# A change to a kernel

A Trainium2 kernel in raw Bass. Each change is traced through the code before it is run; then its result is given, and at the end why.

## The inputs

From the reference program:

~~~python
kernel_name = 'mk_adaln_d1_jaxref_r8_d32ec3'
_drawn_inputs = setup_inputs
def setup_inputs(seed: int=0):
    np.random.seed(seed)
    _w = jnp.asarray
    def _L0_attn_setup():
        import jax, jax.numpy as jnp
        import numpy as np
        DIM = 128
        NUM_HEADS = 16
        DIM_HEAD = 64
        INNER = NUM_HEADS * DIM_HEAD
        def rotate_half(t):
            x1, x2 = jnp.split(t, 2, axis=-1)
            return jnp.concatenate([-x2, x1], axis=-1)
        def rope_pos(n, d, dtype=jnp.float32):
            inv_freq = 1.0 / 10000.0 ** (jnp.arange(0, d, 2, dtype=jnp.float32) / d)
            freqs = jnp.arange(n, dtype=jnp.float32)[:, None] * inv_freq[None, :]
            return jnp.concatenate([freqs, freqs], axis=-1).astype(dtype)
        def apply_rope(pos, t):
            return t * jnp.cos(pos) + rotate_half(t) * jnp.sin(pos)
        key = jax.random.key(seed)
        k1, k2, k3, k4 = jax.random.split(key, 4)
        b, n = (2, 256)
        x = jax.random.normal(k1, (b, n, DIM), dtype=jnp.float32)
        s = DIM ** (-0.5)
        Wq = jax.random.normal(k2, (DIM, INNER), dtype=jnp.float32) * s
        Wkv = jax.random.normal(k3, (DIM, 2 * DIM_HEAD), dtype=jnp.float32) * s
        Wo = jax.random.normal(k4, (INNER, DIM), dtype=jnp.float32) * INNER ** (-0.5)
        return {'x': x, 'Wq': Wq, 'Wkv': Wkv, 'Wo': Wo}
    _L0_attn_in = _L0_attn_setup()
    def _L0_ffn_setup():
        import jax, jax.numpy as jnp
        import numpy as np
        TOP_K = 2
        N_EXPERTS = 8
        key = jax.random.key(seed)
        k1, k2, k3, k4 = jax.random.split(key, 4)
        B, C, L, O, E = (8, 512, 128, 128, N_EXPERTS)
        scale = 1.0 / np.sqrt(L)
        return {'x': jax.random.normal(k1, (B, C, L), dtype=jnp.float32), 'gate_w': jax.random.normal(k2, (E, L), dtype=jnp.float32) * scale, 'expert_w': jax.random.normal(k3, (E, O, L), dtype=jnp.float32) * scale, 'expert_b': jax.random.normal(k4, (E, O), dtype=jnp.float32) * scale}
    _L0_ffn_in = _L0_ffn_setup()
    _L0_c = _w((lambda *s: np.random.randn(*s).astype(np.float32) * 0.05)(2, 128))
    _L0_wmod = _w((lambda *s: np.random.randn(*s).astype(np.float32) * 0.05)(128, 6 * 128) * 128 ** (-0.5))
    _d = {'L0_attn_x': _L0_attn_in['x'], 'L0_attn_Wq': _L0_attn_in['Wq'], 'L0_attn_Wkv': _L0_attn_in['Wkv'], 'L0_attn_Wo': _L0_attn_in['Wo'], 'L0_ffn_gate_w': _L0_ffn_in['gate_w'], 'L0_ffn_expert_w': _L0_ffn_in['expert_w'], 'L0_ffn_expert_b': _L0_ffn_in['expert_b'], 'L0_c': _L0_c, 'L0_wmod': _L0_wmod}
    _x0 = _d['L0_attn_x']
    _d['L0_attn_x'] = jax.random.normal(jax.random.fold_in(jax.random.key(seed), 1), (2, 1024, 128), dtype=_x0.dtype)
    del _x0
    return _d
def setup_inputs(seed=0):
    import zlib
    import numpy as np
    out = dict(_drawn_inputs(seed))
    spreads = {}
    factors = {'L0_ffn_expert_b': 6.066}
    for name, (base, spread) in spreads.items():
        noise = np.random.default_rng([zlib.crc32(name.encode()), seed]).standard_normal(out[name].shape)
        drawn = base * np.exp(spread * noise) if base else spread * noise
        out[name] = jnp.asarray(drawn.astype(out[name].dtype))
    for name, factor in factors.items():
        out[name] = (out[name] * factor).astype(out[name].dtype)
    return out
~~~

## The kernel

This version passes the check below. Parts that the changes do not touch are left out, as marked.

~~~python
import numpy as np
import concourse.bass as bass
from concourse import mybir
from contextlib import ExitStack
B, N, DIM = 2, 1024, 128
HEADS, DH = 16, 64
HALF = DH // 2
EXPERTS, TOPK = 8, 2
T = 128
TILES = N // T
PAIRS = HEADS // 2
STEPS = PAIRS * B
TOTAL = TILES * STEPS
BANK = 512
SCALE = float(DH) ** -0.5
EPS = 1e-5
MASKED = 3.0e38
SA, CA, GA, SB, CB, GB = range(6)
LOOPS = ((2, 8), (10, 14))
def blocks(j):
    return j + 1
def uses(j):
    return 1 if blocks(j) <= 4 else 2
def stages(j, step):
    table = {
        0: [("kv", j + 1)],
        1: [("wo", j - 1), ("comb_T", j - 2)],
        8: [("norm1_T", j + 2), ("bias", j - 2)],
        9: [("norm2_T", j - 1), ("k_T", j + 1)],
        14: [("router", j - 1)],
    }
    return [(name, t) for name, t in table.get(step, []) if 0 <= t < TILES]
HEAD = [("norm1_T", 0), ("kv", 0), ("q_first", 0), ("q_second", 0), ("k_T", 0), ("norm1_T", 1)]
TAIL = [("comb_T", TILES - 2), ("bias", TILES - 2), ("ffn0", TILES - 2), ("ffn1", TILES - 2),
        ("norm2_T", TILES - 1), ("router", TILES - 1),
        ("comb_T", TILES - 1), ("bias", TILES - 1), ("ffn0", TILES - 1), ("ffn1", TILES - 1)]
FILLS = {"norm1_T": (1, 0), "kv": (0, 1), "q_first": (1, 1), "q_second": (1, 1), "k_T": (1, 0),
# ... lines 38 to 42 left out
    def stage(name, t):
        nonlocal a, b
        at_stage[name, t] = (a, b)
        a, b = a + FILLS[name][0], b + FILLS[name][1]
# ... lines 47 to 49 left out
        for step in range(STEPS):
# ... lines 51 to 57 left out
AT_STEP, AT_STAGE = ledger()
RSTD = {(1, 0): 1, (1, 1): 2}
# ... lines 60 to 65 left out
def bank_counts(j, step):
    if isinstance(step, tuple):
        step, first = step
        a, b = AT_STEP[j, first]
        return (step - first) * uses(j) + a, (step - first) * uses(j) + b
    return AT_STEP[j, step]
def plan(j):
    steps, at = [], 0
    for first, end in LOOPS:
        steps += list(range(at, first)) + [(first, end)]
        at = end
    return steps + list(range(at, STEPS))
def score_chunks(j):
    width = blocks(j) * T
    if width % BANK == T and width > BANK:
        return T, [(0, BANK - T), (BANK - T, width)]
    return 0, [(c, min(c + BANK, width)) for c in range(0, width, BANK)]
def build(nc, x, wq, wkv, wo, gate, expert_w, expert_b, c_t, wmod,
          cos_q, sin_q, cos_k, sin_k, ident, mask, out):
    f32, f32r, bf16, u32 = mybir.dt.float32, mybir.dt.float32r, mybir.dt.bfloat16, mybir.dt.uint32
    ALU, ACT, AX = mybir.AluOpType, mybir.ActivationFunctionType, mybir.AxisListType
    ctx = ExitStack()
    with ctx:
        def sb(name, shape, dt=f32):
            return ctx.enter_context(nc.sbuf_tensor(name, shape, dt))
        def bank(name, shape):
            return ctx.enter_context(nc.psum_tensor(name, shape, f32))
        def sem(name):
            return ctx.enter_context(nc.semaphore(name))
# ... lines 95 to 123 left out
        mean_var2 = sb("mean_var2", [T, B, 2])
        var_eps2 = sb("var_eps2", [T, B])
        rstd2 = sb("rstd2", [T, B])
# ... lines 127 to 142 left out
        P = [sb(f"P{i}", [T, N]) for i in range(2)]
        PT = [[sb(f"PT{i}{h}", [T, N]) for h in range(2)] for i in range(2)]
# ... lines 145 to 165 left out
        S = [bank(f"S{h}", [T, N]) for h in range(2)]
# ... lines 167 to 170 left out
        o_out, o_query, o_expert, o_recip = (o_ps[:, i * T:(i + 1) * T] for i in range(4))
        def halves_swapped(columns):
            (pitch, parts), (_, n) = columns.ap
            return bass.AP(tensor=columns.tensor, offset=columns.offset + HALF,
                           ap=[[pitch, parts], [DH, n // DH], [-HALF, 2], [1, HALF]])
# ... lines 176 to 211 left out
        y_added = sem("y_added")
# ... lines 213 to 218 left out
        def _(sp):
# ... lines 220 to 233 left out
            def feed(j, hp, b, s):
                if not (isinstance(s, int) and s < 2):
                    sp.wait_ge(q_turned, s - 1)
                sp.dma_start(q_feed[b][:].bitcast(f32).rearrange("p h d -> p (h d)"),
                             q_split[:, j % 2, b].bitcast(f32).rearrange("p n h s d -> p (n h s d)")
                             [:, bass.ds(hp * 4 * DH, 4 * DH)]).then_inc(q_fed[b], 16)
            def store(t):
                for b in range(B):
                    sp.wait_ge(out_ready, B * t + b + 1)
                    sp.dma_start(out[b, t * T:(t + 1) * T, :], out_sb[b][:]).then_inc(stored, 16)
            for j in range(TILES):
                if j == 0:
                    sp.wait_ge(wide_ready, 2)
                else:
                    sp.wait_ge(q_ready, (j - 1) * STEPS + 2)
                for b in range(B):
                    feed(j, 0, b, j * STEPS + b)
                if j >= 1:
                    sp.wait_ge(q_ready, (j - 1) * STEPS + PAIRS)
                with sp.Fori(1, PAIRS // 2) as hp:
                    for b in range(B):
# ... lines 255 to 257 left out
                else:
                    sp.wait_ge(q_ready, j * STEPS)
                if j >= 3:
                    store(j - 3)
# ... lines 262 to 268 left out
        def _(pe):
            def fill(free, count):
                pe.wait_ge(free, count)
            def queries(s, b):
                pe.wait_ge(q_fed[b], s * 8 + (16 - 8 * b))
                if not (isinstance(s, int) and s < 1):
                    pe.wait_ge(qT_ready, s)
                turned = q_ps[:].bitcast(f32r)
                nc.tensor.transpose(turned[:, 0:T], q_feed[b][:, 0, :], ident_r[:])
                nc.tensor.transpose(turned[:, T:2 * T], q_feed[b][:, 1, :], ident_r[:]).then_inc(q_turned, 1)
            def qk(j, s, b, h):
                if h == 0:
                    pe.wait_ge(qT_ready, s + 1)
                if not (isinstance(s, int) and s < 1):
                    pe.wait_ge(probs[h], s)
                width = blocks(j) * T
                at, pieces = score_chunks(j)
                for c0, c1 in pieces:
                    nc.tensor.matmul(S[h][:, at + c0:at + c1], qT[b][:, h, :], k_stack[:, 0, b, c0:c1],
                                     start=True, stop=False)
                    nc.tensor.matmul(S[h][:, at + c0:at + c1], qT[b][:, h, :], k_stack[:, 1, b, c0:c1],
                                     start=False, stop=(c1 < width))
                nc.tensor.matmul(S[h][:, at + width - T:at + width], ident_bf[:], mask_bf[:],
                                 start=False, stop=True).then_inc(scores[h], 1)
            def turn_probs(j, s, step, h):
# ... lines 294 to 296 left out
                if uses(j) == 1:
                    chunks = [((bankA, bankB)[h], (fullA, fullB)[h], (freeA, freeB)[h], (a, b)[h], 0, nb)]
                else:
                    chunks = [(bankA, fullA, freeA, a + h, 0, 4), (bankB, fullB, freeB, b + h, 4, nb)]
                for bank_, full, free, count, k0, k1 in chunks:
# ... lines 302 to 306 left out
            def side_work(j, s, hp, b, last_in_bank):
                if not (isinstance(s, int) and s < 1):
                    if isinstance(s, int) and s == 1:
                        pe.wait_ge(rope_parts, 1)
                    else:
                        pe.wait_ge(o_free, s - 1)
                if j + 1 < TILES:
                    ins = nc.tensor.matmul(o_query, h1T[:, (j + 1) % 2, b, :], wq_sb[:, bass.ds(hp * 2 * DH, 2 * DH)],
                                           start=True, stop=True)
                    if last_in_bank:
                        ins.then_inc(o_full, 1)
                if j >= 2:
                    nc.tensor.matmul(o_expert, h2T[:, j % 2, b, :], we_sb[:, bass.ds(hp * DIM, DIM)],
                                     start=True, stop=True)
            def pv(j, s, step, b):
# ... lines 322 to 333 left out
            def stage(name, t):
# ... lines 335 to 348 left out
                elif name in ("q_first", "q_second"):
                    c = int(name == "q_second")
                    for i, (bank_, full, free, count) in enumerate(((bankA, fullA, freeA, a), (bankB, fullB, freeB, b))):
                        fill(free, count)
# ... lines 353 to 363 left out
                elif name == "wo":
                    pe.wait_ge(o_free, (t + 1) * STEPS)
                    fill(freeA, a)
                    for i in range(B):
                        for hp in range(PAIRS):
                            last = nc.tensor.matmul(bankA[:, i * DIM:(i + 1) * DIM], oT[t % 2][:, i, hp, :],
                                                    wo_sb[:, hp, :], start=(hp == 0), stop=(hp == PAIRS - 1))
                    last.then_inc(fullA, 1)
                elif name == "norm2_T":
# ... lines 373 to 398 left out
                elif name in ("ffn0", "ffn1"):
                    i = int(name[3])
                    for bank_, full, free, count, c in ((bankA, fullA, freeA, a, 0), (bankB, fullB, freeB, b, 1)):
                        fill(free, count)
                        nc.tensor.matmul(bank_[:], h2T[:, t % 2, i, :], we_sb[:, c * BANK:(c + 1) * BANK],
                                         start=True, stop=True).then_inc(full, 1)
            def one_step(j, step, at, hp, b, prev, nxt):
                s = step + j * STEPS
                if not (isinstance(s, int) and s + 2 >= TOTAL):
                    queries(s + 2, b)
                for h in range(2):
                    if nxt is not None:
                        qk(nxt, s + 1, 1 - b, h)
                    turn_probs(j, s, at, h)
                side_work(j, s, hp, b, prev is None)
                if prev is not None:
                    pv(prev[0], s - 1, prev[1], 1 - b)
            pe.wait_ge(silu_ready, 1)
            for n, m in enumerate((SA, CA, SB, CB)):
# ... lines 418 to 436 left out
            for j in range(TILES):
                for step in plan(j):
                    if isinstance(step, tuple):
                        with pe.Fori(step[0] // 2, step[1] // 2) as hp:
                            for b in range(B):
                                at = hp * 2 + b
                                one_step(j, at, (at, step[0]), hp, b, (j, (at - 1, step[0])), j)
                        continue
                    prev = (j, step - 1) if step else ((j - 1, STEPS - 1) if j else None)
                    nxt = j if step < STEPS - 1 else (j + 1 if j + 1 < TILES else None)
                    if step == STEPS - 1 and nxt is not None:
                        pe.wait_ge(freeA, AT_STAGE["k_T", nxt][0] + 1)
                    one_step(j, step, step, step // 2, step % 2, prev, nxt)
                    if step == 0 and j == 1:
                        pe.wait_ge(loaded["late"], 64)
                    for name, t in stages(j, step):
                        stage(name, t)
            for h in range(2):
                pe.wait_ge(probs[h], TOTAL)
            pe.wait_ge(o_free, TOTAL - 1)
            for i in range(B):
                for hp in range(PAIRS - i):
                    last = nc.tensor.matmul(S[i][:, 0:DIM], oT[(TILES - 1) % 2][:, i, hp, :], wo_sb[:, hp, :],
                                            start=(hp == 0), stop=(i == 0 and hp == PAIRS - 1))
            pv(TILES - 1, TOTAL - 1, STEPS - 1, 1)
            pe.wait_ge(o_free, TOTAL)
            nc.tensor.matmul(S[1][:, 0:DIM], oT[(TILES - 1) % 2][:, 1, PAIRS - 1, :], wo_sb[:, PAIRS - 1, :],
                             start=False, stop=True).then_inc(wo_last, 1)
            for name, t in TAIL:
                stage(name, t)
        @block.scalar
        def _(act):
# ... lines 469 to 473 left out
            def turn_queries(s, b):
                act.wait_ge(q_turned, s + 1)
                nc.scalar.copy(qT[b][:].rearrange("p h t -> p (h t)"), q_ps[:, 0:2 * T]).then_inc(qT_ready, 1)
            def keep_probs(j, s, at, b, h):
                a, _ = bank_counts(j, at)
                if uses(j) == 1 and h == 1:
                    return
                cols = min(blocks(j), 4) * T
                act.wait_ge(fullA, a + (h + 1))
                if not (isinstance(s, int) and s < 2):
                    act.wait_ge(o_full, s)
                nc.scalar.copy(PT[b][h][:, 0:cols], bankA[:, 0:cols]).then_inc(freeA, 1)
            def exponential(j, s, b, h, turned):
                act.wait_ge(least_ready[h], s + 1)
                if turned is not None:
                    act.wait_ge(*turned)
                width, at = blocks(j) * T, score_chunks(j)[0]
                nc.scalar.activation(P[h][:, 0:width], S[h][:, at:at + width], ACT.Exp,
                                     bias=least[:, h:h + 1], scale=-1.0,
                                     accum_out=sums[b][:, h:h + 1]).then_inc(probs[h], 1)
            def one_step(j, step, at, b, nxt):
                s = step + j * STEPS
                if not (isinstance(s, int) and s + 2 >= TOTAL):
                    turn_queries(s + 2, b)
                a, bb = bank_counts(j, at)
                for h in range(2):
                    keep_probs(j, s, at, b, h)
                    if nxt is not None:
                        if uses(j) == 1:
                            turned = ((fullA, a + 1), (fullB, bb + 1))[h]
                        else:
                            turned = (fullB, bb + (h + 1))
                        if not (isinstance(s, int) and s < 1):
                            act.wait_ge(recips_ready, s)
                        exponential(nxt, s + 1, 1 - b, h, turned)
            def stage(name, t):
                a, b = AT_STAGE[name, t]
                if name == "norm1_T":
                    act.wait_ge(fullA, a + 1)
                    if t == 0:
                        act.wait_ge(freeA, 1)
                    for i in range(B):
                        last = nc.scalar.activation(h1T[:, t % 2, i, :], bankA[:, i * T:(i + 1) * T], ACT.Identity,
                                                    bias=mod_cols[:, 0, i:i + 1], scale=mod_cols[:, 1, i:i + 1])
                    last.then_inc(freeA, 1)
                elif name == "norm2_T":
                    act.wait_ge(fullB, b + 1)
                    for i in range(B):
                        last = nc.scalar.activation(h2T[:, t % 2, i, :], bankB[:, i * T:(i + 1) * T], ACT.Identity,
                                                    bias=mod_cols[:, 2, i:i + 1], scale=mod_cols[:, 3, i:i + 1])
                    last.then_inc(freeB, 1)
                elif name in ("q_first", "q_second"):
                    c = int(name == "q_second")
                    for i in range(B):
                        act.wait_ge(wide_sum, 2 * c + i + 1)
                        nc.scalar.copy(q_split[:, 0, i, 4 * c:4 * c + 4, :, 0, :].rearrange("p n h d -> p (n h) d"),
                                       wide_cos[:, i]).then_inc(wide_high, 1)
                elif name == "k_T":
                    act.wait_ge(fullA, a + 1)
                    nc.scalar.copy(k_stack[:, :, :, t * T:(t + 1) * T],
                                   bankA[:].rearrange("p (s b t) -> p s b t", s=2, b=B)).then_inc(freeA, 1)
                elif name == "router":
                    act.wait_ge(sorted_ready, t + 1)
                    for i in range(B):
                        last = nc.scalar.activation(e_sorted[:, i, :], sorted_l[:, i, :], ACT.Exp,
                                                    bias=neg_top[:, i:i + 1], accum_out=e_sum[:, i:i + 1])
                    last.then_inc(router_exp, 1)
# ... lines 541 to 550 left out
            for h in range(2):
                exponential(0, 0, 0, h, None)
            for j in range(TILES):
                for step in plan(j):
                    if isinstance(step, tuple):
                        with act.Fori(step[0] // 2, step[1] // 2) as hp:
                            for b in range(B):
                                one_step(j, hp * 2 + b, (hp * 2 + b, step[0]), b, j)
                        continue
                    nxt = j if step < STEPS - 1 else (j + 1 if j + 1 < TILES else None)
                    one_step(j, step, step, step % 2, nxt)
                    for name, t in stages(j, step):
                        stage(name, t)
# ... lines 564 to 566 left out
        def _(dve):
            links = [0]
            def link(ins):
                links[0] += 1
                ins.then_inc(dve_link, 1)
                dve.wait_ge(dve_link, links[0])
            def smallest(j, s, h):
                dve.wait_ge(scores[h], s + 1)
                width, at = blocks(j) * T, score_chunks(j)[0]
                nc.vector.tensor_reduce(least[:, h:h + 1], S[h][:, at:at + width], AX.X, ALU.min)\
                    .then_inc(least_ready[h], 1)
            def keep_probs(j, s, at, b, h):
                _, bc = bank_counts(j, at)
                if uses(j) == 1 and h == 0:
                    return
                first = 0 if uses(j) == 1 else 4
                cols = (blocks(j) - first) * T
                dve.wait_ge(fullB, bc + 1 if uses(j) == 1 else bc + (h + 1))
                if not (isinstance(s, int) and s < 2):
                    dve.wait_ge(o_full, s)
                nc.vector.tensor_copy(PT[b][h][:, first * T:first * T + cols], bankB[:, 0:cols]).then_inc(freeB, 1)
            def reciprocals(s, b):
                dve.wait_ge(probs[1], s + 1)
                if not (isinstance(s, int) and s < 2):
                    dve.wait_ge(rows_ready, s - 1)
                nc.vector.reciprocal(recips[b][:], sums[b][:]).then_inc(recips_ready, 1)
            def keep_output(j, s, hp, b):
                nc.vector.tensor_copy(recip_cols[:], o_recip).then_inc(cols_ready, 1)
                dve.wait_ge(cols_ready, s + 1)
                nc.vector.tensor_tensor(oT[j % 2][:, b].rearrange("p h t -> p (h t)")[:, bass.ds(hp * T, T)],
                                        o_out, recip_cols[:], ALU.mult).then_inc(o_free, 1)
            def expert(j, step, hp, b):
                weight = comb[:, b, bass.ds(hp, 1)]
                if isinstance(step, int) and step < 2:
                    ins = nc.vector.tensor_scalar(y[b][:], o_expert, weight, None, ALU.mult)
                else:
                    dve.wait_ge(y_added, step + ((j - 2) * STEPS - 1))
                    ins = nc.vector.scalar_tensor_tensor(out=y[b][:], in0=o_expert, scalar=weight, in1=y[b][:],
                                                         op0=ALU.mult, op1=ALU.add)
                ins.then_inc(y_added, 1)
            def one_step(j, step, at, hp, b, nxt, prev, prev_hp):
                s = step + j * STEPS
                for h in range(2):
                    if nxt is not None:
                        smallest(nxt, s + 1, h)
                    keep_probs(j, s, at, b, h)
                reciprocals(s, b)
                dve.wait_ge(o_full, s + 1)
                if j + 1 < TILES:
                    if not (isinstance(s, int) and s < 2):
                        dve.wait_ge(q_ready, s - 1)
                    rope(o_query, rope_cos[:, b], rope_sin[:, b], cosq_sb[:, j + 1, :], sinq_sb[:, j + 1, :], 2)\
                        .then_inc(rope_parts, 1)
                if j >= 2:
                    expert(j, step, hp, b)
                if prev is not None:
                    keep_output(prev, s - 1, prev_hp, 1 - b)
            def norm_stats(tiles, stats_, mean_var_):
                for i in range(B):
                    last = nc.vector.bn_stats(stats_[:, i, :], tiles[:, i, :])
                link(last)
                for i in range(B):
                    last = nc.vector.bn_aggr(mean_var_[:, i, :], stats_[:, i, :])
                last.then_inc(stats_ready, 1)
            def normalise(tiles, dst, mean_var_, rstd_, ready):
                for i in range(B):
                    last = nc.vector.tensor_scalar(dst[:, i, :], tiles[:, i, :], mean_var_[:, i, 0:1],
                                                   rstd_[:, i:i + 1], ALU.subtract, ALU.mult)
                last.then_inc(ready, 1)
            def norm1_stats(t):
                if t < TILES:
                    norm_stats(x_sb[:, :, t, :], stats, mean_var)
            def norm1(t):
                if t < TILES:
                    dve.wait_ge(rstd_ready, RSTD[1, t])
                    if t >= 1:
                        dve.wait_ge(fullA, AT_STAGE["norm1_T", t - 1][0] + 1)
                    normalise(x_sb[:, :, t, :], normed1, mean_var, rstd, normed1_ready)
            def norm2_stats(t):
                dve.wait_ge(x1_ready, t + 1)
                norm_stats(x_sb[:, :, t, :], stats2, mean_var2)
            def norm2(t):
                dve.wait_ge(rstd_ready, RSTD[2, t])
                normalise(x_sb[:, :, t, :], normed2, mean_var2, rstd2, normed2_ready)
            def rope(columns, dst_cos, dst_sin, cos, sin, heads):
                nc.vector.tensor_tensor(dst_cos, columns.rearrange("p (h d) -> p h d", d=DH),
                                        cos.unsqueeze(1).to_broadcast([T, heads, DH]), ALU.mult)
                return nc.vector.tensor_tensor(
                    dst_sin.rearrange("p h (x d) -> p h x d", x=2), halves_swapped(columns),
                    sin.rearrange("p (x d) -> p x d", x=2).unsqueeze(1).to_broadcast([T, heads, 2, HALF]), ALU.mult)
            def stage(name, t):
                a, b = AT_STAGE[name, t]
# ... lines 659 to 668 left out
                elif name in ("q_first", "q_second"):
                    c = int(name == "q_second")
                    def low(i):
                        dve.wait_ge(wide_high, 2 * c + i + 1)
                        heads = q_split[:, 0, i, 4 * c:4 * c + 4]
                        nc.vector.tensor_tensor(heads[:, :, :, 1, :].rearrange("p n h d -> p (n h) d"), wide_cos[:, i],
                                                heads[:, :, :, 0, :].rearrange("p n h d -> p (n h) d").bitcast(f32),
                                                ALU.subtract).then_inc(wide_ready, 1)
# ... lines 677 to 681 left out
                            .then_inc(free, 1)
                    for i in range(B):
                        low(i)
                elif name == "wo":
                    dve.wait_ge(fullA, a + 1)
                    nc.vector.tensor_tensor(attn[:], bankA[:, 0:B * DIM].rearrange("p (b d) -> p b d", b=B),
                                            gates[:, 0], ALU.mult).then_inc(freeA, 1)
                elif name == "router":
                    dve.wait_ge(fullA, a + 1)
                    nc.vector.tensor_copy(logits[:], bankA[:, 0:B * EXPERTS].rearrange("p (b e) -> p b e", b=B))\
                        .then_inc(freeA, 1)
                    dve.wait_ge(freeA, a + 1)
                    for i in range(B):
                        last = nc.vector.max(sorted_l[:, i, :], logits[:, i, :])
                    link(last)
                    nc.vector.tensor_scalar(neg_top[:], sorted_l[:, :, 0], -1.0, None, ALU.mult).then_inc(sorted_ready, 1)
                    for i in range(B):
                        last = nc.vector.max_index(top_idx[:, i, :], sorted_l[:, i, :], logits[:, i, :])
                    link(last)
                    link(nc.vector.tensor_copy(top_idx_f[:], top_idx[:]))
                elif name == "comb_T":
                    dve.wait_ge(fullB, b + 1)
                    nc.vector.tensor_copy(combT[:], bankB[0:EXPERTS, 0:B * T].rearrange("p (b t) -> p b t", b=B))\
                        .then_inc(freeB, 1)
                elif name == "bias":
                    dve.wait_ge(fullA, a + 1)
                    if t < TILES - 2:
                        dve.wait_ge(y_added, t * STEPS + 2)
                        for i in range(B):
                            last = nc.vector.tensor_tensor(y[i][:], y[i][:], bankA[:, i * DIM:(i + 1) * DIM], ALU.add)
                    else:
                        for i in range(B):
                            last = nc.vector.tensor_copy(y[i][:], bankA[:, i * DIM:(i + 1) * DIM])
                    last.then_inc(freeA, 1)
                    dve.wait_ge(freeA, a + 1)
                elif name in ("ffn0", "ffn1"):
                    i = int(name[3])
                    for bank_, full, free, count, c in ((bankA, fullA, freeA, a, 0), (bankB, fullB, freeB, b, 1)):
                        dve.wait_ge(full, count + 1)
                        for e in range(4):
                            ins = nc.vector.scalar_tensor_tensor(
                                out=y[i][:], in0=bank_[:, e * DIM:(e + 1) * DIM],
                                scalar=comb[:, i, 4 * c + e:4 * c + e + 1], in1=y[i][:],
                                op0=ALU.mult, op1=ALU.add)
                            if e == 3:
                                ins.then_inc(free, 1)
                                dve.wait_ge(free, count + 1)
                            else:
                                link(ins)
                    gate_y(t, i)
            def gate_y(t, i):
                if t >= 1:
                    dve.wait_ge(out_ready, B * (t - 1) + i + 1)
                nc.vector.tensor_tensor(y_gated[i][:], y[i][:], gates[:, 1, i, :], ALU.mult).then_inc(y_ready, 1)
            def combine_weights(t):
                dve.wait_ge(router_exp, t + 1)
                link(nc.vector.reciprocal(e_rec[:], e_sum[:]))
                link(nc.vector.tensor_tensor(top_w[:], e_sorted[:, :, 0:TOPK],
                                             e_rec[:].unsqueeze(2).to_broadcast([T, B, TOPK]), ALU.mult))
                for i in range(B):
                    for k in range(TOPK):
                        last = nc.vector.tensor_scalar(comb_k[:, i, k, :], iota_sb[:], top_idx_f[:, i, k:k + 1],
                                                       top_w[:, i, k:k + 1], ALU.is_equal, ALU.mult)
                link(last)
                if t >= 1:
                    dve.wait_ge(y_ready, B * t)
                    dve.wait_ge(fullB, AT_STAGE["comb_T", t - 1][1] + 1)
                nc.vector.tensor_tensor(comb[:], comb_k[:, :, 0, :], comb_k[:, :, 1, :], ALU.add).then_inc(comb_ready, 1)
                dve.wait_ge(comb_ready, t + 1)
            dve.wait_ge(loaded["x0"], 16 * B)
# ... lines 752 to 754 left out
            link(nc.vector.reciprocal(silu[:, 0, :], silu[:, 1, :]))
            link(nc.vector.tensor_tensor(silu[:, 2, :], silu[:, 0, :], c_sb[:], ALU.mult))
            nc.vector.tensor_copy(silu_rows[:], silu[:, 2, :].unsqueeze(2).to_broadcast([DIM, B, T])).then_inc(silu_ready, 1)
            norm1(0)
            dve.wait_ge(fullA, 1)
            cols = bankA[:, 0:4 * B].rearrange("p (m b) -> p m b", b=B)
            nc.vector.tensor_copy(mod_cols[:, 0:4:2, :], cols[:, 0:4:2, :])
            nc.vector.tensor_scalar_add(mod_cols[:, 1:4:2, :], cols[:, 1:4:2, :], 1.0).then_inc(freeA, 1)
            dve.wait_ge(fullB, 1)
            nc.vector.tensor_copy(gate_tmp[:, 2, :], bankB[:]).then_inc(freeB, 1)
            dve.wait_ge(loaded["tables"], 64)
            norm1_stats(1)
            for name, t in HEAD:
                if (name, t) == ("norm1_T", 1):
                    norm1(1)
                stage(name, t)
            for h in range(2):
                smallest(0, 0, h)
            def gate_rows():
                g = gate_tmp[:, 2, :]
                link(nc.vector.tensor_scalar(gate_tmp[:, 0, :], g, -1.0, None, ALU.mult))
                link(nc.vector.tensor_tensor(gate_tmp[:, 1, :], g, gate_tmp[:, 0, :], ALU.max))
                nc.vector.tensor_scalar(gate_tmp[:, 1, :], gate_tmp[:, 1, :], 0.25, None, ALU.max)
                link(nc.vector.tensor_scalar(gate_tmp[:, 0, :], g, 0.0, 2.0, ALU.is_ge, ALU.mult))
                link(nc.vector.tensor_scalar(gate_tmp[:, 0, :], gate_tmp[:, 0, :], -1.0, None, ALU.add))
                link(nc.vector.tensor_tensor(gates[:].rearrange("p g b d -> p (g b d)"), gate_tmp[:, 0, :],
                                             gate_tmp[:, 1, :], ALU.mult))
            for j in range(TILES):
                for step in plan(j):
                    if isinstance(step, tuple):
                        with dve.Fori(step[0] // 2, step[1] // 2) as hp:
                            for b in range(B):
                                one_step(j, hp * 2 + b, (hp * 2 + b, step[0]), hp, b, j, j, hp - (1 - b))
                        if step[1] == 8 and j >= 1:
                            norm2_stats(j - 1)
                        continue
                    prev = j if step else (j - 1 if j else None)
                    prev_hp = (step - 1) // 2 if step else PAIRS - 1
                    nxt = j if step < STEPS - 1 else (j + 1 if j + 1 < TILES else None)
                    one_step(j, step, step, step // 2, step % 2, nxt, prev, prev_hp)
                    if step == 0 and j == 0:
                        gate_rows()
                        dve.wait_ge(loaded["x1"], 16 * B)
                        dve.wait_ge(consts_ready, 1)
                    if step == 8 and j >= 1:
                        norm2(j - 1)
                    for name, t in stages(j, step):
                        stage(name, t)
                    if step == 0:
                        norm1_stats(j + 2)
                    if step == 1:
                        norm1(j + 2)
                    if step == STEPS - 1 and j >= 2:
                        dve.wait_ge(y_added, (j - 1) * STEPS)
                        for i in range(B):
                            gate_y(j - 2, i)
                    if step == STEPS - 1 and j >= 1:
                        combine_weights(j - 1)
            dve.wait_ge(o_full, TOTAL + 1)
            keep_output(TILES - 1, TOTAL - 1, PAIRS - 1, 1)
            stage("comb_T", TILES - 2)
            stage("bias", TILES - 2)
            dve.wait_ge(wo_last, 1)
            for i in range(B):
                last = nc.vector.tensor_tensor(attn[:, i, :], S[i][:, 0:DIM], gates[:, 0, i, :], ALU.mult)
            last.then_inc(attn_last, 1)
            stage("ffn0", TILES - 2)
            norm2_stats(TILES - 1)
            norm2(TILES - 1)
            for name, t in TAIL[3:]:
                if (name, t) == ("comb_T", TILES - 1):
                    combine_weights(t)
                stage(name, t)
        @block.gpsimd
        def _(pool):
            links = [0]
            def link(ins):
                links[0] += 1
                ins.then_inc(pool_link, 1)
                pool.wait_ge(pool_link, links[0])
            def inverse_deviation(count, mean_var_, var_eps_, rstd_):
                pool.wait_ge(stats_ready, count)
                link(nc.gpsimd.tensor_scalar(var_eps_[:], mean_var_[:, :, 1], EPS, None, ALU.add))
                nc.gpsimd.tensor_tensor(rstd_[:], var_eps_[:], minus_half[:], ALU.pow).then_inc(rstd_ready, 1)
            def keys(t):
                pool.wait_ge(freeB, AT_STAGE["kv", t][1] + 1)
                if t >= 1:
                    pool.wait_ge(fullA, AT_STAGE["k_T", t - 1][0] + 1)
                link(nc.gpsimd.tensor_tensor(k_cos[:], k_cos[:], k_sin[:], ALU.add))
                nc.gpsimd.tensor_copy(k_split[:, :, 2, :], k_cos[:])
                link(nc.gpsimd.tensor_copy(k_split[:, :, 0, :], k_cos[:]))
                nc.gpsimd.tensor_tensor(k_split[:, :, 1, :], k_cos[:], k_split[:, :, 0, :].bitcast(f32),
                                        ALU.subtract).then_inc(k_ready, 1)
            def wide_queries(c):
                for i in range(B):
                    a, b = AT_STAGE[("q_first", "q_second")[c], 0]
                    pool.wait_ge((freeA, freeB)[i], (a, b)[i] + 1)
                    nc.gpsimd.tensor_tensor(wide_cos[:, i], wide_cos[:, i], wide_sin[:, i], ALU.add).then_inc(wide_sum, 1)
            def query_pair(j, step, hp, b):
                n = step + (j * STEPS + 1)
                pool.wait_ge(rope_parts, n)
                nc.gpsimd.tensor_tensor(rope_cos[:, b], rope_cos[:, b], rope_sin[:, b], ALU.add).then_inc(rope_sum, 1)
                pair = q_split[:, (j + 1) % 2, b, bass.ds(hp, 1)]
                pool.wait_ge(rope_sum, n)
                nc.gpsimd.tensor_copy(pair[:, :, :, 0, :], rope_cos[:, b].unsqueeze(1)).then_inc(rope_high, 1)
                pool.wait_ge(rope_high, n)
                nc.gpsimd.tensor_tensor(pair[:, :, :, 1, :], rope_cos[:, b].unsqueeze(1),
                                        pair[:, :, :, 0, :].bitcast(f32), ALU.subtract).then_inc(q_ready, 1)
            def rows(s, b):
                pool.wait_ge(recips_ready, s + 1)
                if not (isinstance(s, int) and s < 2):
                    pool.wait_ge(o_full, s)
                nc.gpsimd.tensor_tensor(recip_rows[b][:], recips[b][:].unsqueeze(2).to_broadcast([T, 2, DH]),
                                        ones[:], ALU.mult).then_inc(rows_ready, 1)
            def residual(t):
                if t == TILES - 1:
                    pool.wait_ge(attn_last, 1)
                else:
                    pool.wait_ge(freeA, AT_STAGE["wo", t][0] + 1)
                nc.gpsimd.tensor_tensor(x_sb[:, :, t, :], x_sb[:, :, t, :], attn[:], ALU.add).then_inc(x1_ready, 1)
            def result(t, i):
                pool.wait_ge(y_ready, B * t + i + 1)
                if t >= 1:
                    pool.wait_ge(stored, 16 * B * t)
                nc.gpsimd.tensor_tensor(out_sb[i][:], y_gated[i][:], x_sb[:, i, t, :], ALU.add).then_inc(out_ready, 1)
            nc.gpsimd.memset(minus_half[:], -0.5)
            link(nc.gpsimd.memset(ones[:], 1.0))
            nc.gpsimd.iota(iota_sb[:], pattern=[[1, EXPERTS]], base=0, channel_multiplier=0,
                           allow_small_or_imprecise_dtypes=True).then_inc(consts_ready, 1)
            inverse_deviation(RSTD[1, 0], mean_var, var_eps, rstd)
            inverse_deviation(RSTD[1, 1], mean_var, var_eps, rstd)
            keys(0)
            wide_queries(0)
            wide_queries(1)
            for j in range(TILES):
                if 1 <= j < TILES - 1:
                    pool.wait_ge(q_turned, j * STEPS)
                for step in plan(j):
                    if isinstance(step, tuple):
                        with pool.Fori(step[0] // 2, step[1] // 2) as hp:
                            for b in range(B):
                                rows(hp * 2 + (j * STEPS + b), b)
                                if j + 1 < TILES:
                                    query_pair(j, hp * 2 + b, hp, b)
                        continue
                    rows(j * STEPS + step, step % 2)
                    if j + 1 < TILES:
                        query_pair(j, step, step // 2, step % 2)
                    if step == 0 and j + 1 < TILES:
                        keys(j + 1)
                    if step == 0 and j + 2 < TILES:
                        inverse_deviation(RSTD[1, j + 2], mean_var, var_eps, rstd)
                    if step == 1 and j >= 1:
                        residual(j - 1)
                    if step == 8 and j >= 1:
                        inverse_deviation(RSTD[2, j - 1], mean_var2, var_eps2, rstd2)
                    if step == STEPS - 1 and j >= 2:
                        for i in range(B):
                            result(j - 2, i)
            residual(TILES - 1)
            inverse_deviation(RSTD[2, TILES - 1], mean_var2, var_eps2, rstd2)
            for t in (TILES - 2, TILES - 1):
                for i in range(B):
                    result(t, i)
def rope_tables():
    inv_freq = (1.0 / np.power(np.float32(10000.0), np.arange(0, DH, 2, dtype=np.float32) / np.float32(DH))).astype(np.float32)
    freqs = np.arange(N, dtype=np.float32)[:, None] * inv_freq[None, :]
    cos = np.cos(np.concatenate([freqs, freqs], axis=1)).astype(np.float32)
    sin = np.sin(np.concatenate([-freqs, freqs], axis=1)).astype(np.float32)
    s = np.float32(-SCALE)
    return cos * s, sin * s, cos, sin
def kernel(L0_attn_x, L0_attn_Wq, L0_attn_Wkv, L0_attn_Wo, L0_ffn_gate_w, L0_ffn_expert_w, L0_ffn_expert_b,
           L0_c, L0_wmod):
    import concourse.bacc as bacc
    from concourse.bass_utils import run_bass_kernel_spmd
    cos_q, sin_q, cos_k, sin_k = rope_tables()
    later = np.arange(T)[None, :] > np.arange(T)[:, None]
    arrays = {
        "x": L0_attn_x, "wq": L0_attn_Wq, "wkv": L0_attn_Wkv, "wo": L0_attn_Wo,
        "gate": np.transpose(L0_ffn_gate_w),
        "expert_w": np.transpose(L0_ffn_expert_w, (2, 0, 1)).reshape(DIM, EXPERTS * DIM),
        "expert_b": L0_ffn_expert_b, "c_t": np.transpose(L0_c), "wmod": L0_wmod,
        "cos_q": cos_q, "sin_q": sin_q, "cos_k": cos_k, "sin_k": sin_k,
        "ident": np.eye(T, dtype=np.float32),
        "mask": np.where(later, np.float32(MASKED), np.float32(0.0)),
    }
    arrays = {k: np.ascontiguousarray(v) for k, v in arrays.items()}
    nc = bacc.Bacc("TRN2", target_bir_lowering=False, num_devices=1)
    aps = [nc.dram_tensor(f"{k}_dram", v.shape, mybir.dt.from_np(v.dtype), kind="ExternalInput").ap()
           for k, v in arrays.items()]
    out = nc.dram_tensor("out_dram", (B, N, DIM), mybir.dt.float32, kind="ExternalOutput").ap()
    build(nc, *aps, out)
    r = run_bass_kernel_spmd(nc, [{f"{k}_dram": v for k, v in arrays.items()}], core_ids=[0])
    return r.results[0]["out_dram"]
~~~

## The check

Each version is built for the chip and then run in the instruction-level simulator with its race detector on. The run must end, and the outputs must be finite and agree with the reference within bounds. A version can fail by a data race, a semaphore race, a deadlock, NaN or inf, wrong values, a read of memory that it has not written, or a refusal by the build. The simulator fills memory that was never written with NaN and refuses most reads of bytes that still belong to an earlier tile. The race detector takes semaphore waits and drains, with what follows from them, as order. Queue order serves between TensorE's matmuls and transposes, except in the row-tile case below; on another engine it does not order a compute instruction's write after an earlier compute instruction's read, whatever the distance. It also counts as data races, when nothing orders them, two engines on one PSUM bank and 32-partition quadrant, reads included; two matmuls from different row tiles of one tiling mode into one bank and quadrant; and two Pool instructions in which different Q7 cores both read or both write the same 16 partitions, the cores being counted from each operand's start partition. A wait on an engine's compute instruction covers its earlier compute instructions. Most reads of SBUF or PSUM bytes last written under another tensor's name are refused, padding included.

## Change 1, to the kernel above

~~~diff
--- before.py
+++ after.py
@@ -604,13 +604,17 @@
                     ins = nc.vector.scalar_tensor_tensor(out=y[b][:], in0=o_expert, scalar=weight, in1=y[b][:],
                                                          op0=ALU.mult, op1=ALU.add)
                 ins.then_inc(y_added, 1)
-            def one_step(j, step, at, hp, b, nxt, prev, prev_hp):
+            def one_step(j, step, at, b, nxt, before):
                 s = step + j * STEPS
                 for h in range(2):
                     if nxt is not None:
                         smallest(nxt, s + 1, h)
                     keep_probs(j, s, at, b, h)
+                    if h == 0 and before is not None:
+                        outputs(*before)
                 reciprocals(s, b)
+            def outputs(j, step, hp, b, prev, prev_hp):
+                s = step + j * STEPS
                 dve.wait_ge(o_full, s + 1)
                 if j + 1 < TILES:
                     if not (isinstance(s, int) and s < 2):
@@ -779,19 +783,32 @@
                 link(nc.vector.tensor_scalar(gate_tmp[:, 0, :], gate_tmp[:, 0, :], -1.0, None, ALU.add))
                 link(nc.vector.tensor_tensor(gates[:].rearrange("p g b d -> p (g b d)"), gate_tmp[:, 0, :],
                                              gate_tmp[:, 1, :], ALU.mult))
+            def step_before(s):
+                if s == 0:
+                    return None
+                j, step = divmod(s - 1, STEPS)
+                prev = divmod(s - 2, STEPS) if s >= 2 else (None, 0)
+                return j, step, step // 2, step % 2, prev[0], prev[1] // 2
             for j in range(TILES):
                 for step in plan(j):
                     if isinstance(step, tuple):
                         with dve.Fori(step[0] // 2, step[1] // 2) as hp:
                             for b in range(B):
-                                one_step(j, hp * 2 + b, (hp * 2 + b, step[0]), hp, b, j, j, hp - (1 - b))
-                        if step[1] == 8 and j >= 1:
-                            norm2_stats(j - 1)
+                                one_step(j, hp * 2 + b, (hp * 2 + b, step[0]), b, j,
+                                         (j, hp * 2 + (b - 1), hp - (1 - b), 1 - b, j, hp - 1))
+                        if step[1] == 8:
+                            norm1(j + 2)
+                            if j >= 1:
+                                norm2_stats(j - 1)
                         continue
-                    prev = j if step else (j - 1 if j else None)
-                    prev_hp = (step - 1) // 2 if step else PAIRS - 1
                     nxt = j if step < STEPS - 1 else (j + 1 if j + 1 < TILES else None)
-                    one_step(j, step, step, step // 2, step % 2, nxt, prev, prev_hp)
+                    one_step(j, step, step, step % 2, nxt, step_before(j * STEPS + step))
+                    if step == 0 and j >= 3:
+                        dve.wait_ge(y_added, (j - 2) * STEPS)
+                        for i in range(B):
+                            gate_y(j - 3, i)
+                    if step == 0 and j >= 2:
+                        combine_weights(j - 2)
                     if step == 0 and j == 0:
                         gate_rows()
                         dve.wait_ge(loaded["x1"], 16 * B)
@@ -802,14 +819,11 @@
                         stage(name, t)
                     if step == 0:
                         norm1_stats(j + 2)
-                    if step == 1:
-                        norm1(j + 2)
-                    if step == STEPS - 1 and j >= 2:
-                        dve.wait_ge(y_added, (j - 1) * STEPS)
-                        for i in range(B):
-                            gate_y(j - 2, i)
-                    if step == STEPS - 1 and j >= 1:
-                        combine_weights(j - 1)
+            outputs(*step_before(TOTAL))
+            dve.wait_ge(y_added, (TILES - 2) * STEPS)
+            for i in range(B):
+                gate_y(TILES - 3, i)
+            combine_weights(TILES - 2)
             dve.wait_ge(o_full, TOTAL + 1)
             keep_output(TILES - 1, TOTAL - 1, PAIRS - 1, 1)
             stage("comb_T", TILES - 2)
@@ -908,9 +922,11 @@
                         residual(j - 1)
                     if step == 8 and j >= 1:
                         inverse_deviation(RSTD[2, j - 1], mean_var2, var_eps2, rstd2)
-                    if step == STEPS - 1 and j >= 2:
+                    if step == 0 and j >= 3:
                         for i in range(B):
-                            result(j - 2, i)
+                            result(j - 3, i)
+            for i in range(B):
+                result(TILES - 3, i)
             residual(TILES - 1)
             inverse_deviation(RSTD[2, TILES - 1], mean_var2, var_eps2, rstd2)
             for t in (TILES - 2, TILES - 1):
~~~

### Trace

1. The hunks in order.
 - DVE `one_step` is split. `outputs(...)` (rope, expert, keep_output) now belongs to the previous step and runs after `keep_probs` of h=0. It touches the `o_ps` bank, `y`, `oT`, `recip_cols`, and `o_full`, `rope_parts`, `y_added`, `cols_ready`, `o_free`.
 - `step_before` and new loop arguments are added. `norm1(j + 2)` moves from after step 1 to after loop (2,8).
 - `gate_y` and `combine_weights` move from step 15 of one tile to step 0 of the next. They touch `y_gated`, `comb`, `comb_ready`, `y_ready`.
 - After the loop, DVE adds the last `outputs`, `gate_y(5)` and `combine_weights(6)`.
 - Pool `result(j - 3)` runs at step 0, with `result(5)` after the loop.

2. Indices of the static calls. `step_before(0)` gives None. For s=1 it gives (0,0,0,0,None,0), so no keep_output. For s=2 it gives (0,1,0,1,0,0), so keep_output(0, 0, 0, 0). For s=128 it gives (7,15,7,1,7,7). All agree with the old prev and, where prev is not None, with the old prev_hp.

3. Indices of the loop calls: `(j, hp * 2 + (b - 1), hp - (1 - b), 1 - b, j, hp - 1)`. At hp=1, b=0 this is step 1, pair 0, batch 1, previous pair 0. At hp=1, b=1 it is step 2, pair 1, batch 0, previous pair 0. At hp=6, b=1 it is step 12, pair 6, batch 0, previous pair 5. The numbers are right, but `step` is now an expression of the loop register, even when its value is 1.

4. Does late `outputs` deadlock PE? At PE step s, `side_work` waits `o_free >= s-1`, the keep_output of s-2. That lies in outputs(s-1), inside DVE one_step(s), behind `smallest(s+1, h=0)` and `keep_probs(s, h=0)`. PE issues the h=0 matmuls and transposes before `side_work`. The DVE wait is `o_full >= s`, met by PE step s-1. For s=1 `side_work` waits `rope_parts >= 1`, from outputs(0) in DVE one_step(1). The printed order has no cycle; the waits inside `turn_probs` are left out.

5. Is the `o_ps` bank shared unsafely? PE writes it in side_work(s) after `o_free >= s-1`, and that increment follows rope(s-1), expert(s-1) and the read of `o_out` in outputs(s-1). DVE reads it next after `o_full >= s+1`. The Trainium skill states that two engines on one bank and quadrant collide even on reads; these two waits keep them apart, and the case s=1 rests on `rope_parts`, where tile 0 has no expert.

6. Do the int tests survive the shift? In rope, `if not (isinstance(s, int) and s < 2)` at j=0, s=1 from the loop is now true in the waiting sense, and waits `q_ready >= 0`. That is met at once, and the first use of `rope_cos[:, 1]` needs no wait. This closes for rope.

7. The other int test is in `expert`: `if isinstance(step, int) and step < 2:` takes `tensor_scalar(y[b], o_expert, weight, None, mult)`, the write that starts `y[b]`. Otherwise it waits on `y_added` and runs `scalar_tensor_tensor(... in1=y[b][:] ..., op1=ALU.add)`. Which steps now arrive as integers?
 - Outputs of step 0 come from the static one_step(1): integer 0, so `y[0]` is started.
 - Outputs of step 1 come from the first loop trip, hp=1, b=0, because LOOPS begins at 2. Step is `hp * 2 - 1`, not an int, so the else branch is taken for batch 1.
 Before the change step 1 was a static call and started `y[1]`.

8. Follow this at j=2, the first tile with `if j >= 2: expert(...)`. The wait is `step + ((j - 2) * STEPS - 1)` = 1 + 0 - 1 = 0, which passes. The instruction then reads `y[1]` as in1. Who wrote `y[1]` before? Printed writers are `expert`, `bias` and `ffn0`/`ffn1`. `bias` for t=0 runs at step 8 of j=2, and the ffn stages are in the tail. No expert ran in j=0 or 1, and j=2 step 0 wrote only `y[0]`. The printed memsets cover `minus_half` and `ones` only. The declaration of `y` and a few start lines are left out, with nothing shown to suggest a fill. So `y[1]` is read unwritten, on every schedule.

9. On later tiles the same trip would add tile t-1's finished `y[1]` into tile t, a wrong value in batch 1. That comes after j=2.

10. The remaining places.
 - norm1(j+2) follows step 7, and PE stage norm1_T(j+2) comes after step 8. Its wait on `fullA` for t-1 still stands, and `rstd` for j+2 is made by Pool at step 0 after query_pair(0), whose rope is in DVE one_step(1). No cycle.
 - gate_y(j-3) waits `y_added >= (j-2)*16`, reached by outputs of step 15 of j-1 in one_step(0). Its `out_ready` needs result(j-4), issued one tile earlier.
 - combine_weights(j-2) writes `comb` after that last expert read, and its `y_ready >= B*(j-2)` is met by gate_y(j-3). PE's comb_T is after step 1.
 - PE's wo(j-1) waits `o_free >= j*16`, from outputs of step 0 in DVE one_step(1), before the DVE wo stage.
 - At the end outputs(127) waits `o_full >= 128` and makes `o_free` 127, which PE needs before the last pv. gate_y(5) waits 96 = 6*16 increments, and result(5) precedes residual(7) on Pool, which waits `attn_last`. No cycle.

11. Bias at step 8 adds to `y` after outputs(7). In `keep_output`, `dve.wait_ge(cols_ready, s + 1)` comes after that expert and covers it, so this closes.

12. Weighing: the missing start of `y[1]` is certain and is met first at j=2, hp=1, b=0. The stale sums of later tiles come after it. The forecast is a read of never-written `y[1]`. Such memory is filled with NaN.

Verdict before the run: it reads memory that it has not written, or goes out of bounds (chance of passing: 3 in 100).

### Result

The version deadlocked.

~~~text
DeadlockException: Deadlock detected!
simulate(): machine quiescent with 19 timeline(s) still parked — deadlock:
  core 0 I-10784: parked on SemWait { wait: SyncWait { sync_type: semaphore, id: 125, ant_name: Some("rope_parts"), wait_mode: sem_ge_imm, wait_value: Some(25), wait_reg: None }, receive_overhead_ns: 35 }
  core 0 I-11964: parked on SemWait { wait: SyncWait { sync_type: semaphore, id: 131, ant_name: Some("q_turned"), wait_mode: sem_ge_reg, wait_value: None, wait_reg: Some("SP_tmp_174") }, receive_overhead_ns: 0 }
  core 0 I-1311: parked on SemWait { wait: SyncWait { sync_type: semaphore, id: 140, ant_name: Some("o_free"), wait_mode: sem_ge_imm, wait_value: Some(24), wait_reg: None }, receive_overhead_ns: 29 }
  core 0 I-5911: parked on SemWait { wait: SyncWait { sync_type: semaphore, id: 135, ant_name: Some("least_even"), wait_mode: sem_ge_imm, wait_value: Some(27), wait_reg: None }, receive_overhead_ns: 4 }
[cut]
~~~

## Trying a fix

The message is cut: no `rstd_ready` park is printed. Of the lines shown, `rope_parts >= 25` is Pool's `query_pair` at j=1, step 8 (8 + 16 + 1); `o_free >= 24` is PE's `side_work` at s=25; `least_even >= 27` is likely ACT's `exponential` for s+1=26. All await DVE `one_step(25)`, where the change moved `outputs` of step 24. After `one_step(24)` DVE calls `norm2(0)`, which waits for `rstd_ready`; Pool raises it only in `inverse_deviation(RSTD[2, 0])`, placed after that `query_pair`. The cycle closes. A repair must run `outputs` of step 8 before `norm2`; moving `norm2` to step 9 still precedes its PE stage's need. Trace step 7's slip is hidden behind this: the first trip of DVE's loop passes step 1 as an expression, so it must be static.

~~~diff
--- before.py
+++ after.py
@@ -793,5 +793,10 @@
                 for step in plan(j):
                     if isinstance(step, tuple):
-                        with dve.Fori(step[0] // 2, step[1] // 2) as hp:
+                        first = step[0]
+                        if first == 2:
+                            for early in (2, 3):
+                                one_step(j, early, (early, 2), early % 2, j, step_before(j * STEPS + early))
+                            first = 4
+                        with dve.Fori(first // 2, step[1] // 2) as hp:
                             for b in range(B):
                                 one_step(j, hp * 2 + b, (hp * 2 + b, step[0]), b, j,
@@ -814,5 +819,5 @@
                         dve.wait_ge(loaded["x1"], 16 * B)
                         dve.wait_ge(consts_ready, 1)
-                    if step == 8 and j >= 1:
+                    if step == 9 and j >= 1:
                         norm2(j - 1)
                     for name, t in stages(j, step):
~~~

With `norm2` after `one_step` of step 9, `rope_parts` 25 and `o_free` 24 arrive before DVE waits for `rstd_ready`, and PE's norm2_T still follows step 9. Steps 2 and 3 static on DVE give `expert` the integer 1, so each tile starts `y[1]` afresh; bank counts keep the loop's formula. Risk lies in left-out waits of the stages and `pv`, and in a race or late cycle past tile 1 that the deadlock hid. The printed counts agree, so a pass is more likely than not. Chance of passing: 82 in 100.

The patched version passed the check.

The pass confirms that the two hunks together end the stop; neither was run alone, so the `y[1]` fault itself stays unobserved, and the version was not run on a chip. The patch cures. It gives up DVE's loop form for steps 2 and 3 and runs `norm2` one step later. "A repair must run `outputs` of step 8 before `norm2`" is false: Pool's `inverse_deviation` ahead of `query_pair` would also break the cycle. "so it must be static" is false too: zeroing `y`, with its waits recounted, would serve. That `least_even` belongs to `least_ready` was a guess at a left-out line.

## Why change 1 failed

The rule comes from the code: two in-order queues each wait for a later instruction of the other. Before change 1 the rope of s = 24 stood inside DVE's `one_step(24)`, ahead of `norm2`, so Pool could pass `query_pair` and reach `inverse_deviation`. The Trainium skill's hang page lists unsatisfiable semaphore waits as a cause of hangs, so a chip would hang too (not run).

The trace in hindsight. Step 10 went wrong by omission. It tested `norm1`, observing that Pool makes `rstd` "after query_pair(0), whose rope is in DVE one_step(1)", but never put the same question to `norm2`. Step 4's "The printed order has no cycle" is false too: it weighed only the waits between PE and DVE, and at s = 25 the awaited `o_free` increment also lies behind DVE's `norm2(0)`.

The printed lines sufficed: `if step == 8 and j >= 1: norm2(j - 1)` follows `one_step` on DVE, Pool's `inverse_deviation` at step 8 follows `query_pair`, and the new rope for step 8 sits in the next `one_step`.

Step 12 therefore ranked wrongly. The unstarted `y[1]` would be met at j = 2, after the stop at j = 1. The code supports that second fault, but no run reached it, so step 8's "on every schedule" is false as well. The patched version does not have it: DVE passes steps 2 and 3 as integers, so `expert` gets the integer 1 and starts `y[1]` with `tensor_scalar`.

To carry over. When a producer's work is delayed by one step on an in-order engine queue, list every wait that the engine now issues before that work, and check whether the engine awaited is itself held, directly or through another engine, by the delayed increment before it can signal. Do this inside the loops and at each static stage between them, not only at the first and last step.
